# A change to a kernel

A Trainium2 kernel in Tile for eight cores. Each change is traced through the code before it is run; then its result is given, and at the end why.

## The inputs

From the reference program:

~~~python
kernel_name = 'mk_xattn_ffn_d1_seqx_r4_dc12c7'
~~~

The reference program's inputs, by name, type and shape, before any split over the cores:

~~~text
x: bfloat16 [16, 256, 512]
ctx_2048: bfloat16 [16, 256, 512]
L0_xattn_Wq: bfloat16 [512, 2048]
L0_xattn_Wk: bfloat16 [512, 2048]
L0_xattn_Wv: bfloat16 [512, 2048]
L0_xattn_Wo: bfloat16 [2048, 512]
L0_ffn_w_gate: bfloat16 [2048, 512]
L0_ffn_w_up: bfloat16 [2048, 512]
L0_ffn_w_down: bfloat16 [512, 2048]
~~~

## The kernel

This version passes the check below.

~~~python
import concourse.bass as bass
import concourse.tile as tile
from concourse import mybir
AX = ("core_a", "core_b", "hbm")
BF = mybir.dt.bfloat16
F32 = mybir.dt.float32
I32 = mybir.dt.int32
I16 = mybir.dt.int16
ALU = mybir.AluOpType
ACT = mybir.ActivationFunctionType
AXL = mybir.AxisListType
G8 = [list(range(8))]
EPS = 1e-5
def input_shard_spec():
    return {
        "x": (AX, None, None),
        "ctx_2048": (AX, None, None),
        "L0_ffn_w_gate": (AX, None),
        "L0_ffn_w_up": (AX, None),
        "L0_ffn_w_down": (None, AX),
    }
def bc(ap, axis, n):
    a = ap.unsqueeze(axis)
    shp = list(a.shape)
    shp[axis] = n
    return a.broadcast_to(shp)
def kernel(tc, ins, outs):
    nc = tc.nc
    out = outs[0]
    v, s, g, pe = nc.vector, nc.scalar, nc.gpsimd, nc.tensor
    x_d = ins["x"][:, :, :].flatten_outer_dims().rearrange("(t p) d -> p t d", p=128)
    c_d = ins["ctx_2048"][:, :, :].flatten_outer_dims().rearrange("(t p) d -> p t d", p=128)
    wq_d = ins["L0_xattn_Wq"][:, :].rearrange("(c p) n -> p c n", p=128)
    wk_d = ins["L0_xattn_Wk"][:, :].rearrange("(c p) n -> p c n", p=128)
    wv_d = ins["L0_xattn_Wv"][:, :].rearrange("(c p) n -> p c n", p=128)
    wo_d = ins["L0_xattn_Wo"][:, :].rearrange("(c p) n -> p c n", p=128)
    wg_d = ins["L0_ffn_w_gate"][:, :].rearrange("(c p) n -> p c n", p=128)
    wu_d = ins["L0_ffn_w_up"][:, :].rearrange("(c p) n -> p c n", p=128)
    wd_d = ins["L0_ffn_w_down"][:, :].rearrange("(c p) n -> p c n", p=128)
    out_d = out[:, :, :].flatten_outer_dims().rearrange("(r t p) d -> t p r d", r=8, p=128)
    with (
        tc.sbuf_pool(name="const", bufs=1) as K,
        tc.psum_pool(name="ps", bufs=1) as P,
    ):
        A = tc.sbuf_pool(name="attn", bufs=2, reuse_waits="tile")
        W = A.__enter__()
        ident = K.tile([128, 128], BF, name="ident")
        g.memset(ident[:], 0.0)
        g.affine_select(out=ident[:], in_=ident[:], compare_op=ALU.not_equal, fill=1.0, base=0,
                        pattern=[[-1, 128]], channel_multiplier=1)
        eps_pow = K.tile([128, 4], F32, name="negh")
        v.memset(eps_pow[:], -0.5)
        ctx = K.tile([128, 4, 512], BF, name="ctx")
        x = K.tile([128, 4, 512], BF, name="x")
        nc.scalar.dma_start(out=ctx[:], in_=c_d)
        nc.sync.dma_start(out=x[:], in_=x_d)
        wk, wq, wv = ([W.tile([128, 4, 512], BF, name=n, tag=n, bufs=2) for i in range(4)] for n in ("wk", "wq", "wv"))
        wo = K.tile([128, 16, 512], BF, name="wo")
        for i in range(4):
            sl = slice(i * 512, i * 512 + 512)
            nc.sync.dma_start(out=wk[i][:], in_=wk_d[:, :, sl])
            nc.sync.dma_start(out=wq[i][:], in_=wq_d[:, :, sl])
            nc.sync.dma_start(out=wv[i][:], in_=wv_d[:, :, sl])
            if i == 0:
                wraw = {}
                for n, d, shp in (("g", wg_d, [128, 2, 512]), ("u", wu_d, [128, 2, 512]), ("d", wd_d, [128, 4, 256])):
                    wraw[n] = W.tile(shp, BF, name=f"wraw_{n}", bufs=1)
                    nc.sync.dma_start(out=wraw[n][:], in_=d)
        nc.sync.dma_start(out=wo[:], in_=wo_d)
        def transpose_in(src, dst, t):
            tp = P.tile([128, 4, 128], BF, name="tp", tag="tp", bufs=2)
            for c in range(4):
                pe.transpose(tp[:, c, :], src[:, c * 128:(c + 1) * 128], ident[:])
            s.copy(out=dst[:, :, t * 128:(t + 1) * 128], in_=tp[:])
        def layernorm(src, n, mv, rstd):
            for i in range(n):
                st = W.tile([128, 6], F32, name="bnst")
                v.bn_stats(out=st[:], in_=src[i])
                v.bn_aggr(out=mv[:, i, :], in_=st[:])
            ve = W.tile([128, n], F32, name="ve")
            v.tensor_scalar(out=ve[:], in0=mv[:, :, 1], scalar1=EPS, scalar2=None, op0=ALU.add)
            g.tensor_tensor(out=rstd, in0=ve[:], in1=eps_pow[:, 0:n], op=ALU.pow)
        def block_scales(am, nb, tagp):
            e = W.tile([128, nb], F32, name=f"e_{tagp}")
            v.tensor_scalar(out=e[:].bitcast(I32), in0=am.bitcast(I32), scalar1=0x7F800000, scalar2=None,
                            op0=ALU.bitwise_and)
            sc = W.tile([128, nb], F32, name=f"sc_{tagp}")
            v.tensor_scalar(out=sc[:], in0=e[:], scalar1=2.0 ** -125, scalar2=0.25, op0=ALU.max, op1=ALU.mult)
            inv = W.tile([128, nb], F32, name=f"inv_{tagp}")
            v.reciprocal(out=inv[:], in_=sc[:])
            scb = W.tile([128, nb], BF, name=f"scb_{tagp}")
            invb = W.tile([128, nb], BF, name=f"invb_{tagp}")
            v.tensor_copy(out=scb[:], in_=sc[:])
            v.tensor_copy(out=invb[:], in_=inv[:])
            return scb, invb
        def round_mx(y, n, shift, lim, tagp):
            v.tensor_scalar(out=y, in0=y, scalar1=lim, scalar2=-lim, op0=ALU.min, op1=ALU.max)
            a = W.tile([128, n], BF, name=f"a_{tagp}")
            v.tensor_scalar(out=a[:].bitcast(I16), in0=y.bitcast(I16), scalar1=0x7F80, scalar2=None, op0=ALU.bitwise_and)
            v.tensor_scalar(out=a[:], in0=a[:], scalar1=1.0, scalar2=1.5 * 2.0 ** shift, op0=ALU.max, op1=ALU.mult)
            t = W.tile([128, n], F32, name=f"t_{tagp}", bufs=1 if n > 512 else 2)
            g.tensor_tensor(out=t[:], in0=y, in1=a[:], op=ALU.add)
            g.tensor_tensor(out=y, in0=t[:], in1=a[:], op=ALU.subtract)
        cT = K.tile([128, 4, 512], BF, name="cT")
        for t in range(4):
            transpose_in(ctx[:, t, :], cT, t)
        xT = K.tile([128, 4, 512], BF, name="xT")
        mv1 = K.tile([128, 4, 2], F32, name="mv1")
        rs1 = K.tile([128, 4], F32, name="rs1")
        layernorm([x[:, t, :] for t in range(4)], 4, mv1, rs1[:])
        for t in range(4):
            xn = W.tile([128, 512], BF, name="xn")
            v.tensor_scalar(out=xn[:], in0=x[:, t, :], scalar1=mv1[:, t, 0:1], scalar2=rs1[:, t:t + 1],
                            op0=ALU.subtract, op1=ALU.mult)
            transpose_in(xn, xT, t)
        oT = K.tile([128, 16, 512], BF, name="oT")
        def project(i):
            kT = W.tile([128, 4, 512], BF, name="kT")
            qT = W.tile([128, 4, 512], BF, name="qT")
            vv = W.tile([128, 4, 512], BF, name="vv")
            for h in range(4):
                pk = P.tile([128, 512], F32, name="mm", tag="mm", bufs=4)
                for c in range(4):
                    pe.matmul(pk[:], lhsT=wk[i][:, c, h * 128:(h + 1) * 128], rhs=cT[:, c, :], start=c == 0, stop=c == 3)
                s.copy(out=kT[:, h, :], in_=pk[:])
                pq = P.tile([128, 512], F32, name="mm", tag="mm", bufs=4)
                for c in range(4):
                    pe.matmul(pq[:], lhsT=wq[i][:, c, h * 128:(h + 1) * 128], rhs=xT[:, c, :], start=c == 0, stop=c == 3)
                v.tensor_scalar(out=qT[:, h, :], in0=pq[:], scalar1=128.0 ** -0.5, scalar2=None, op0=ALU.mult)
            for t in range(4):
                pv = P.tile([128, 512], F32, name="mm", tag="mm", bufs=4)
                for c in range(4):
                    pe.matmul(pv[:], lhsT=cT[:, c, t * 128:(t + 1) * 128], rhs=wv[i][:, c, :], start=c == 0, stop=c == 3)
                (s.copy if t % 2 else v.tensor_copy)(out=vv[:, t, :], in_=pv[:])
            return kT, qT, vv
        def attend(i, kqv):
            kT, qT, vv = kqv
            for b in range(2):
                for hh in range(2):
                    po = P.tile([128, 2, 256], F32, name="po", tag="po", bufs=1)
                    for h2 in range(2):
                        h = hh * 2 + h2
                        ps = P.tile([128, 2, 256], F32, name="mm", tag="mm", bufs=4)
                        for qt in range(2):
                            pe.matmul(ps[:, qt, :], lhsT=qT[:, h, b * 256 + qt * 128:b * 256 + qt * 128 + 128],
                                      rhs=kT[:, h, b * 256:(b + 1) * 256], start=True, stop=True)
                        nm = W.tile([128, 2], F32, name="nm", bufs=4)
                        v.tensor_reduce(out=nm[:], in_=ps[:], axis=AXL.X, op=ALU.max, negate=True)
                        pp = W.tile([128, 2, 256], BF, name="pp", bufs=3)
                        sm = W.tile([128, 2], F32, name="sm", bufs=4)
                        for qt in range(2):
                            s.activation(out=pp[:, qt, :], in_=ps[:, qt, :], func=ACT.Exp, bias=nm[:, qt:qt + 1],
                                         accum_out=sm[:, qt:qt + 1])
                        rc = W.tile([128, 2], F32, name="rc", bufs=4)
                        v.reciprocal(out=rc[:], in_=sm[:])
                        pt = P.tile([128, 2, 256], BF, name="tp", tag="tp", bufs=2)
                        for qt in range(2):
                            g.tensor_scalar(out=pp[:, qt, :], in0=pp[:, qt, :], scalar1=rc[:, qt:qt + 1], scalar2=1.0,
                                            op0=ALU.mult, op1=ALU.mult)
                            for kt in range(2):
                                pe.transpose(pt[:, kt, qt * 128:(qt + 1) * 128], pp[:, qt, kt * 128:(kt + 1) * 128], ident[:])
                        pts = W.tile([128, 2, 256], BF, name="pts", bufs=3)
                        v.tensor_copy(out=pts[:], in_=pt[:])
                        for kt in range(2):
                            pe.matmul(po[:, h2, :], lhsT=vv[:, b * 2 + kt, h * 128:(h + 1) * 128], rhs=pts[:, kt, :],
                                      start=kt == 0, stop=kt == 1)
                    hg = i * 4 + hh * 2
                    s.copy(out=oT[:, hg:hg + 2, b * 256:(b + 1) * 256], in_=po[:])
        wgall = K.tile([128, 8, 4, 256], BF, name="wgall")
        wuall = K.tile([128, 8, 4, 256], BF, name="wuall")
        wdall = K.tile([128, 8, 2, 512], BF, name="wdall")
        def quant_weight(n):
            raw = wraw[n]
            nr, nf = (2, 512) if n != "d" else (4, 256)
            nb = nf // 32
            am = W.tile([128, nr * nb], F32, name="wam")
            v.tensor_reduce(out=am[:].rearrange("p (r b) -> p r b", r=nr),
                            in_=raw[:].rearrange("p r (b j) -> p r b j", j=32), axis=AXL.X, op=ALU.max,
                            apply_absolute_value=True)
            scb, invb = block_scales(am[:], nr * nb, "w")
            y = W.tile([128, 1024], BF, name="wy", bufs=1)
            y4 = y[:].rearrange("p (r j b) -> p r j b", r=nr, j=32)
            for r in range(nr):
                v.tensor_tensor(out=y4[:, r], in0=raw[:, r, :].rearrange("p (b j) -> p j b", j=32),
                                in1=bc(invb[:, r * nb:(r + 1) * nb], 1, 32), op=ALU.mult)
            round_mx(y[:], 1024, 22, 6.0, "w")
            for r in range(nr):
                v.tensor_tensor(out=y4[:, r], in0=y4[:, r], in1=bc(scb[:, r * nb:(r + 1) * nb], 1, 32), op=ALU.mult)
            yf = y[:].rearrange("p (r f) -> p r f", r=nr)
            if n != "d":
                mine = W.tile([128, 4, 256], BF, name=f"mine_{n}", bufs=1)
                for r in range(2):
                    tp = P.tile([128, 4, 128], BF, name="tp", tag="tp", bufs=2)
                    for c in range(4):
                        pe.transpose(tp[:, c, :], yf[:, r, c * 128:(c + 1) * 128], ident[:])
                    for c in range(4):
                        v.tensor_copy(
                            out=mine[:, c, :].rearrange("p (j b) -> p b j", j=32)[:, r * 4:(r + 1) * 4, :],
                            in_=tp[:, c, :].rearrange("p (b j) -> p b j", j=32))
                dst = wgall if n == "g" else wuall
                pat = "R p c i -> S p R c i"
            else:
                mine = W.tile([128, 2, 512], BF, name="mine_d", bufs=1)
                for e in range(2):
                    tp = P.tile([128, 4, 128], BF, name="tp", tag="tp", bufs=2)
                    for c in range(4):
                        pe.transpose(tp[:, c, :], yf[:, c, e * 128:(e + 1) * 128], ident[:])
                    v.tensor_copy(out=mine[:, e, :], in_=tp[:].rearrange("p c i -> p (c i)"))
                dst = wdall
                pat = "R p e i -> S p R e i"
            with tc.collective(replica_groups=G8, shared_outs=[dst[:]], sems=1) as cc:
                inc = cc.remote_dma_broadcast_einops(dst[:], mine[:], remote_sem=cc.sems[0], repeat=pat)
                cc.wait_inc(cc.sems[0], inc, acquire=[dst[:]])
        kqv = project(0)
        for i in range(4):
            nxt = project(i + 1) if i < 3 else None
            attend(i, kqv)
            kqv = nxt
            if i < 3:
                quant_weight("gud"[i])
        A.__exit__(None, None, None)
        B = tc.sbuf_pool(name="ffn", bufs=2, reuse_waits="tile")
        W = B.__enter__()
        x1 = K.tile([128, 4, 512], F32, name="x1")
        xqT = K.tile([128, 4, 512], BF, name="xqT")
        for t in range(4):
            pw = P.tile([128, 512], F32, name="po", tag="po", bufs=1)
            for h in range(16):
                pe.matmul(pw[:], lhsT=oT[:, h, t * 128:(t + 1) * 128], rhs=wo[:, h, :], start=h == 0, stop=h == 15)
            v.tensor_tensor(out=x1[:, t, :], in0=pw[:], in1=x[:, t, :], op=ALU.add)
            mv = W.tile([128, 1, 2], F32, name="mv2")
            rs = W.tile([128, 1], F32, name="rs2")
            layernorm([x1[:, t, :]], 1, mv, rs[:])
            xn = W.tile([128, 512], BF, name="xn2")
            v.tensor_scalar(out=xn[:].rearrange("p (j b) -> p b j", j=32),
                            in0=x1[:, t, :].rearrange("p (b j) -> p b j", j=32), scalar1=mv[:, 0, 0:1], scalar2=rs[:],
                            op0=ALU.subtract, op1=ALU.mult)
            am = W.tile([128, 16], F32, name="xam")
            v.tensor_reduce(out=am[:], in_=xn[:].rearrange("p (j b) -> p b j", j=32), axis=AXL.X, op=ALU.max,
                            apply_absolute_value=True)
            scb, invb = block_scales(am[:], 16, "x")
            xv = xn[:].rearrange("p (j b) -> p j b", j=32)
            v.tensor_tensor(out=xv, in0=xv, in1=bc(invb[:], 1, 32), op=ALU.mult)
            round_mx(xn[:], 512, 20, 7.5, "x")
            v.tensor_tensor(out=xv, in0=xv, in1=bc(scb[:], 1, 32), op=ALU.mult)
            transpose_in(xn, xqT, t)
        for t in range(4):
            pd = P.tile([128, 512], F32, name="pd", tag="pd", bufs=1)
            for q in range(4):
                pg = P.tile([128, 512], F32, name="mm", tag="mm", bufs=4)
                pu = P.tile([128, 512], F32, name="mm", tag="mm", bufs=4)
                for w, p_ in ((wgall, pg), (wuall, pu)):
                    for c in range(4):
                        pe.matmul(p_[:], lhsT=xqT[:, c, t * 128:(t + 1) * 128], rhs=w[:, 2 * q:2 * q + 2, c, :],
                                  start=c == 0, stop=c == 3)
                sg = W.tile([128, 512], F32, name="sg")
                s.activation(out=sg[:], in_=pg[:], func=ACT.Silu)
                y = W.tile([128, 512], BF, name="iy", bufs=3)
                v.tensor_tensor(out=y[:], in0=pu[:], in1=sg[:], op=ALU.mult)
                am = W.tile([128, 16], F32, name="iam")
                v.tensor_reduce(out=am[:].rearrange("p (s b) -> p s b", s=2),
                                in_=y[:].rearrange("p (s j b) -> p s b j", s=2, j=32), axis=AXL.X, op=ALU.max,
                                apply_absolute_value=True)
                scb, invb = block_scales(am[:], 16, "i")
                y4 = y[:].rearrange("p (s j b) -> p s j b", s=2, j=32)
                v.tensor_tensor(out=y4, in0=y4, in1=bc(invb[:].rearrange("p (s b) -> p s b", s=2), 2, 32), op=ALU.mult)
                round_mx(y[:], 512, 20, 7.5, "i")
                v.tensor_tensor(out=y4, in0=y4, in1=bc(scb[:].rearrange("p (s b) -> p s b", s=2), 2, 32), op=ALU.mult)
                tp = P.tile([128, 4, 128], BF, name="tp", tag="tp", bufs=2)
                for c in range(4):
                    pe.transpose(tp[:, c, :], y[:, c * 128:(c + 1) * 128], ident[:])
                iT = W.tile([128, 4, 128], BF, name="iT", bufs=3)
                s.copy(out=iT[:], in_=tp[:])
                for c in range(4):
                    pe.matmul(pd[:], lhsT=iT[:, c, :], rhs=wdall[:, 2 * q + c // 2, c % 2, :],
                              start=q == 0 and c == 0, stop=q == 3 and c == 3)
            om = W.tile([128, 512], BF, name="om")
            v.tensor_tensor(out=om[:], in0=pd[:], in1=x1[:, t, :], op=ALU.add)
            ev = W.tile([128, 8, 512], BF, name="ev")
            with tc.collective(replica_groups=G8, shared_outs=[ev[:]], sems=1) as cc:
                inc = cc.remote_dma_broadcast_einops(ev[:], om[:], remote_sem=cc.sems[0], repeat="R p d -> S p R d")
                cc.wait_inc(cc.sems[0], inc, acquire=[ev[:]])
            nc.sync.dma_start(out=out_d[t], in_=ev[:])
        B.__exit__(None, None, None)
~~~

## The check

Each version is built for the chip and then run in the instruction-level simulator with its race detector on. The run must end, and the outputs must be finite and agree with the reference within bounds. A version can fail by a data race, a semaphore race, a deadlock, NaN or inf, wrong values, a read of memory that it has not written, or a refusal by the build. The simulator fills memory that was never written with NaN and refuses most reads of bytes that still belong to an earlier tile. Tile gives a tile its slot at its first write; tiles of one tag take their slots in the order in which the code first writes them, while other ready work may be reordered; a deadlock over slots is found when the kernel is built.

## Change 1, to the kernel above

~~~diff
--- before.py
+++ after.py
@@ -40,8 +40,10 @@
     out_d = out[:, :, :].flatten_outer_dims().rearrange("(r t p) d -> t p r d", r=8, p=128)
     with (
         tc.sbuf_pool(name="const", bufs=1) as K,
-        tc.psum_pool(name="ps", bufs=1) as P,
+        tc.manual_schedule(engines={mybir.EngineType.PE}),
     ):
+        PA = tc.psum_pool(name="psa", bufs=1)
+        P = PA.__enter__()
         A = tc.sbuf_pool(name="attn", bufs=2, reuse_waits="tile")
         W = A.__enter__()
         ident = K.tile([128, 128], BF, name="ident")
@@ -81,17 +83,13 @@
             v.tensor_scalar(out=ve[:], in0=mv[:, :, 1], scalar1=EPS, scalar2=None, op0=ALU.add)
             g.tensor_tensor(out=rstd, in0=ve[:], in1=eps_pow[:, 0:n], op=ALU.pow)
         def block_scales(am, nb, tagp):
-            e = W.tile([128, nb], F32, name=f"e_{tagp}")
-            v.tensor_scalar(out=e[:].bitcast(I32), in0=am.bitcast(I32), scalar1=0x7F800000, scalar2=None,
-                            op0=ALU.bitwise_and)
-            sc = W.tile([128, nb], F32, name=f"sc_{tagp}")
-            v.tensor_scalar(out=sc[:], in0=e[:], scalar1=2.0 ** -125, scalar2=0.25, op0=ALU.max, op1=ALU.mult)
-            inv = W.tile([128, nb], F32, name=f"inv_{tagp}")
-            v.reciprocal(out=inv[:], in_=sc[:])
+            e = W.tile([128, nb], I16, name=f"e_{tagp}")
+            v.tensor_scalar(out=e[:], in0=am.bitcast(I16), scalar1=0x7F80, scalar2=None, op0=ALU.bitwise_and)
             scb = W.tile([128, nb], BF, name=f"scb_{tagp}")
+            v.tensor_scalar(out=scb[:].bitcast(I16), in0=e[:], scalar1=256, scalar2=256, op0=ALU.max, op1=ALU.subtract)
             invb = W.tile([128, nb], BF, name=f"invb_{tagp}")
-            v.tensor_copy(out=scb[:], in_=sc[:])
-            v.tensor_copy(out=invb[:], in_=inv[:])
+            v.tensor_scalar(out=invb[:].bitcast(I16), in0=scb[:].bitcast(I16), scalar1=-1, scalar2=32512,
+                            op0=ALU.mult, op1=ALU.add)
             return scb, invb
         def round_mx(y, n, shift, lim, tagp):
             v.tensor_scalar(out=y, in0=y, scalar1=lim, scalar2=-lim, op0=ALU.min, op1=ALU.max)
@@ -108,64 +106,74 @@
         mv1 = K.tile([128, 4, 2], F32, name="mv1")
         rs1 = K.tile([128, 4], F32, name="rs1")
         layernorm([x[:, t, :] for t in range(4)], 4, mv1, rs1[:])
+        xns = []
         for t in range(4):
-            xn = W.tile([128, 512], BF, name="xn")
+            xn = W.tile([128, 512], BF, name="xn", bufs=4)
             v.tensor_scalar(out=xn[:], in0=x[:, t, :], scalar1=mv1[:, t, 0:1], scalar2=rs1[:, t:t + 1],
                             op0=ALU.subtract, op1=ALU.mult)
-            transpose_in(xn, xT, t)
+            xns.append(xn)
         oT = K.tile([128, 16, 512], BF, name="oT")
-        def project(i):
+        def proj_items(i):
             kT = W.tile([128, 4, 512], BF, name="kT")
             qT = W.tile([128, 4, 512], BF, name="qT")
             vv = W.tile([128, 4, 512], BF, name="vv")
-            for h in range(4):
-                pk = P.tile([128, 512], F32, name="mm", tag="mm", bufs=4)
-                for c in range(4):
-                    pe.matmul(pk[:], lhsT=wk[i][:, c, h * 128:(h + 1) * 128], rhs=cT[:, c, :], start=c == 0, stop=c == 3)
-                s.copy(out=kT[:, h, :], in_=pk[:])
-                pq = P.tile([128, 512], F32, name="mm", tag="mm", bufs=4)
-                for c in range(4):
-                    pe.matmul(pq[:], lhsT=wq[i][:, c, h * 128:(h + 1) * 128], rhs=xT[:, c, :], start=c == 0, stop=c == 3)
-                v.tensor_scalar(out=qT[:, h, :], in0=pq[:], scalar1=128.0 ** -0.5, scalar2=None, op0=ALU.mult)
-            for t in range(4):
-                pv = P.tile([128, 512], F32, name="mm", tag="mm", bufs=4)
-                for c in range(4):
-                    pe.matmul(pv[:], lhsT=cT[:, c, t * 128:(t + 1) * 128], rhs=wv[i][:, c, :], start=c == 0, stop=c == 3)
-                (s.copy if t % 2 else v.tensor_copy)(out=vv[:, t, :], in_=pv[:])
-            return kT, qT, vv
-        def attend(i, kqv):
-            kT, qT, vv = kqv
-            for b in range(2):
-                for hh in range(2):
-                    po = P.tile([128, 2, 256], F32, name="po", tag="po", bufs=1)
-                    for h2 in range(2):
-                        h = hh * 2 + h2
-                        ps = P.tile([128, 2, 256], F32, name="mm", tag="mm", bufs=4)
-                        for qt in range(2):
-                            pe.matmul(ps[:, qt, :], lhsT=qT[:, h, b * 256 + qt * 128:b * 256 + qt * 128 + 128],
-                                      rhs=kT[:, h, b * 256:(b + 1) * 256], start=True, stop=True)
-                        nm = W.tile([128, 2], F32, name="nm", bufs=4)
-                        v.tensor_reduce(out=nm[:], in_=ps[:], axis=AXL.X, op=ALU.max, negate=True)
-                        pp = W.tile([128, 2, 256], BF, name="pp", bufs=3)
-                        sm = W.tile([128, 2], F32, name="sm", bufs=4)
-                        for qt in range(2):
-                            s.activation(out=pp[:, qt, :], in_=ps[:, qt, :], func=ACT.Exp, bias=nm[:, qt:qt + 1],
-                                         accum_out=sm[:, qt:qt + 1])
-                        rc = W.tile([128, 2], F32, name="rc", bufs=4)
-                        v.reciprocal(out=rc[:], in_=sm[:])
-                        pt = P.tile([128, 2, 256], BF, name="tp", tag="tp", bufs=2)
-                        for qt in range(2):
-                            g.tensor_scalar(out=pp[:, qt, :], in0=pp[:, qt, :], scalar1=rc[:, qt:qt + 1], scalar2=1.0,
-                                            op0=ALU.mult, op1=ALU.mult)
-                            for kt in range(2):
-                                pe.transpose(pt[:, kt, qt * 128:(qt + 1) * 128], pp[:, qt, kt * 128:(kt + 1) * 128], ident[:])
-                        pts = W.tile([128, 2, 256], BF, name="pts", bufs=3)
-                        v.tensor_copy(out=pts[:], in_=pt[:])
-                        for kt in range(2):
-                            pe.matmul(po[:, h2, :], lhsT=vv[:, b * 2 + kt, h * 128:(h + 1) * 128], rhs=pts[:, kt, :],
-                                      start=kt == 0, stop=kt == 1)
-                    hg = i * 4 + hh * 2
-                    s.copy(out=oT[:, hg:hg + 2, b * 256:(b + 1) * 256], in_=po[:])
+            def kq(w, src, dst, h, sc):
+                def f():
+                    p_ = P.tile([128, 512], F32, name="mm", tag="mm", bufs=2)
+                    for c in range(4):
+                        pe.matmul(p_[:], lhsT=w[:, c, h * 128:(h + 1) * 128], rhs=src[:, c, :], start=c == 0, stop=c == 3)
+                    s.mul(out=dst[:, h, :], in_=p_[:], mul=sc)
+                return f
+            def vf(t):
+                def f():
+                    p_ = P.tile([128, 512], F32, name="mm", tag="mm", bufs=2)
+                    for c in range(4):
+                        pe.matmul(p_[:], lhsT=cT[:, c, t * 128:(t + 1) * 128], rhs=wv[i][:, c, :], start=c == 0, stop=c == 3)
+                    s.copy(out=vv[:, t, :], in_=p_[:])
+                return f
+            k = [kq(wk[i], cT, kT, h, 1.0) for h in range(4)]
+            q = [kq(wq[i], xT, qT, h, 128.0 ** -0.5) for h in range(4)]
+            w = [vf(t) for t in range(4)]
+            return (kT, qT, vv), k, q, w
+        class Unit:
+            pass
+        def stage_s(u):
+            kT, qT, vv = kqv[u.i]
+            ps = P.tile([128, 2, 256], F32, name="s", tag="s", bufs=3)
+            for qt in range(2):
+                pe.matmul(ps[:, qt, :], lhsT=qT[:, u.h, u.b * 256 + qt * 128:u.b * 256 + qt * 128 + 128],
+                          rhs=kT[:, u.h, u.b * 256:(u.b + 1) * 256], start=True, stop=True)
+            nm = W.tile([128, 2], F32, name="nm", bufs=4)
+            v.tensor_reduce(out=nm[:], in_=ps[:], axis=AXL.X, op=ALU.max, negate=True)
+            u.pp = W.tile([128, 2, 256], BF, name="pp", bufs=4)
+            sm = W.tile([128, 2], F32, name="sm", bufs=4)
+            for qt in range(2):
+                s.activation(out=u.pp[:, qt, :], in_=ps[:, qt, :], func=ACT.Exp, bias=nm[:, qt:qt + 1],
+                             accum_out=sm[:, qt:qt + 1])
+            rc = W.tile([128, 2], F32, name="rc", bufs=4)
+            v.reciprocal(out=rc[:], in_=sm[:])
+            for qt in range(2):
+                g.tensor_scalar(out=u.pp[:, qt, :], in0=u.pp[:, qt, :], scalar1=rc[:, qt:qt + 1], scalar2=1.0,
+                                op0=ALU.mult, op1=ALU.mult)
+        def stage_t(u):
+            pt = P.tile([128, 2, 256], BF, name="tp", tag="tp", bufs=2)
+            for qt in range(2):
+                for kt in range(2):
+                    pe.transpose(pt[:, kt, qt * 128:(qt + 1) * 128], u.pp[:, qt, kt * 128:(kt + 1) * 128], ident[:])
+            u.pts = W.tile([128, 2, 256], BF, name="pts", bufs=3)
+            v.tensor_copy(out=u.pts[:], in_=pt[:])
+        po_cur = [None]
+        def stage_v(u):
+            vv = kqv[u.i][2]
+            if u.h % 2 == 0:
+                po_cur[0] = P.tile([128, 2, 256], F32, name="po", tag="po", bufs=1)
+            po = po_cur[0]
+            for kt in range(2):
+                pe.matmul(po[:, u.h % 2, :], lhsT=vv[:, u.b * 2 + kt, u.h * 128:(u.h + 1) * 128], rhs=u.pts[:, kt, :],
+                          start=kt == 0, stop=kt == 1)
+            if u.h % 2:
+                hg = u.i * 4 + u.h - 1
+                s.copy(out=oT[:, hg:hg + 2, u.b * 256:(u.b + 1) * 256], in_=po[:])
         wgall = K.tile([128, 8, 4, 256], BF, name="wgall")
         wuall = K.tile([128, 8, 4, 256], BF, name="wuall")
         wdall = K.tile([128, 8, 2, 512], BF, name="wdall")
@@ -173,12 +181,12 @@
             raw = wraw[n]
             nr, nf = (2, 512) if n != "d" else (4, 256)
             nb = nf // 32
-            am = W.tile([128, nr * nb], F32, name="wam")
+            am = W.tile([128, nr * nb], BF, name="wam")
             v.tensor_reduce(out=am[:].rearrange("p (r b) -> p r b", r=nr),
                             in_=raw[:].rearrange("p r (b j) -> p r b j", j=32), axis=AXL.X, op=ALU.max,
                             apply_absolute_value=True)
             scb, invb = block_scales(am[:], nr * nb, "w")
-            y = W.tile([128, 1024], BF, name="wy", bufs=1)
+            y = W.tile([128, 1024], BF, name="wy", bufs=3)
             y4 = y[:].rearrange("p (r j b) -> p r j b", r=nr, j=32)
             for r in range(nr):
                 v.tensor_tensor(out=y4[:, r], in0=raw[:, r, :].rearrange("p (b j) -> p j b", j=32),
@@ -189,7 +197,7 @@
             yf = y[:].rearrange("p (r f) -> p r f", r=nr)
             if n != "d":
                 mine = W.tile([128, 4, 256], BF, name=f"mine_{n}", bufs=1)
-                for r in range(2):
+                def tr(r):
                     tp = P.tile([128, 4, 128], BF, name="tp", tag="tp", bufs=2)
                     for c in range(4):
                         pe.transpose(tp[:, c, :], yf[:, r, c * 128:(c + 1) * 128], ident[:])
@@ -201,33 +209,28 @@
                 pat = "R p c i -> S p R c i"
             else:
                 mine = W.tile([128, 2, 512], BF, name="mine_d", bufs=1)
-                for e in range(2):
+                def tr(e):
                     tp = P.tile([128, 4, 128], BF, name="tp", tag="tp", bufs=2)
                     for c in range(4):
                         pe.transpose(tp[:, c, :], yf[:, c, e * 128:(e + 1) * 128], ident[:])
                     v.tensor_copy(out=mine[:, e, :], in_=tp[:].rearrange("p c i -> p (c i)"))
                 dst = wdall
                 pat = "R p e i -> S p R e i"
-            with tc.collective(replica_groups=G8, shared_outs=[dst[:]], sems=1) as cc:
-                inc = cc.remote_dma_broadcast_einops(dst[:], mine[:], remote_sem=cc.sems[0], repeat=pat)
-                cc.wait_inc(cc.sems[0], inc, acquire=[dst[:]])
-        kqv = project(0)
-        for i in range(4):
-            nxt = project(i + 1) if i < 3 else None
-            attend(i, kqv)
-            kqv = nxt
-            if i < 3:
-                quant_weight("gud"[i])
-        A.__exit__(None, None, None)
-        B = tc.sbuf_pool(name="ffn", bufs=2, reuse_waits="tile")
-        W = B.__enter__()
+            def send():
+                with tc.collective(replica_groups=G8, shared_outs=[dst[:]], sems=1) as cc:
+                    inc = cc.remote_dma_broadcast_einops(dst[:], mine[:], remote_sem=cc.sems[0], repeat=pat)
+                    cc.wait_inc(cc.sems[0], inc, acquire=[dst[:]])
+            return [lambda: tr(0), lambda: (tr(1), send())]
         x1 = K.tile([128, 4, 512], F32, name="x1")
         xqT = K.tile([128, 4, 512], BF, name="xqT")
-        for t in range(4):
-            pw = P.tile([128, 512], F32, name="po", tag="po", bufs=1)
-            for h in range(16):
-                pe.matmul(pw[:], lhsT=oT[:, h, t * 128:(t + 1) * 128], rhs=wo[:, h, :], start=h == 0, stop=h == 15)
-            v.tensor_tensor(out=x1[:, t, :], in0=pw[:], in1=x[:, t, :], op=ALU.add)
+        pws = {}
+        def wo_part(t, hs):
+            if t not in pws:
+                pws[t] = P.tile([128, 512], F32, name="mm", tag="mm", bufs=2)
+            for h in hs:
+                pe.matmul(pws[t][:], lhsT=oT[:, h, t * 128:(t + 1) * 128], rhs=wo[:, h, :], start=h == 0, stop=h == 15)
+        def ln2(t):
+            v.tensor_tensor(out=x1[:, t, :], in0=pws[t][:], in1=x[:, t, :], op=ALU.add)
             mv = W.tile([128, 1, 2], F32, name="mv2")
             rs = W.tile([128, 1], F32, name="rs2")
             layernorm([x1[:, t, :]], 1, mv, rs[:])
@@ -235,7 +238,7 @@
             v.tensor_scalar(out=xn[:].rearrange("p (j b) -> p b j", j=32),
                             in0=x1[:, t, :].rearrange("p (b j) -> p b j", j=32), scalar1=mv[:, 0, 0:1], scalar2=rs[:],
                             op0=ALU.subtract, op1=ALU.mult)
-            am = W.tile([128, 16], F32, name="xam")
+            am = W.tile([128, 16], BF, name="xam")
             v.tensor_reduce(out=am[:], in_=xn[:].rearrange("p (j b) -> p b j", j=32), axis=AXL.X, op=ALU.max,
                             apply_absolute_value=True)
             scb, invb = block_scales(am[:], 16, "x")
@@ -243,42 +246,123 @@
             v.tensor_tensor(out=xv, in0=xv, in1=bc(invb[:], 1, 32), op=ALU.mult)
             round_mx(xn[:], 512, 20, 7.5, "x")
             v.tensor_tensor(out=xv, in0=xv, in1=bc(scb[:], 1, 32), op=ALU.mult)
-            transpose_in(xn, xqT, t)
+            return xn
+        kqv = {}
+        kqv[0], k, q, w = proj_items(0)
+        k[0](), k[1]()
         for t in range(4):
-            pd = P.tile([128, 512], F32, name="pd", tag="pd", bufs=1)
-            for q in range(4):
-                pg = P.tile([128, 512], F32, name="mm", tag="mm", bufs=4)
-                pu = P.tile([128, 512], F32, name="mm", tag="mm", bufs=4)
-                for w, p_ in ((wgall, pg), (wuall, pu)):
-                    for c in range(4):
-                        pe.matmul(p_[:], lhsT=xqT[:, c, t * 128:(t + 1) * 128], rhs=w[:, 2 * q:2 * q + 2, c, :],
-                                  start=c == 0, stop=c == 3)
-                sg = W.tile([128, 512], F32, name="sg")
-                s.activation(out=sg[:], in_=pg[:], func=ACT.Silu)
-                y = W.tile([128, 512], BF, name="iy", bufs=3)
-                v.tensor_tensor(out=y[:], in0=pu[:], in1=sg[:], op=ALU.mult)
-                am = W.tile([128, 16], F32, name="iam")
-                v.tensor_reduce(out=am[:].rearrange("p (s b) -> p s b", s=2),
-                                in_=y[:].rearrange("p (s j b) -> p s b j", s=2, j=32), axis=AXL.X, op=ALU.max,
-                                apply_absolute_value=True)
-                scb, invb = block_scales(am[:], 16, "i")
-                y4 = y[:].rearrange("p (s j b) -> p s j b", s=2, j=32)
-                v.tensor_tensor(out=y4, in0=y4, in1=bc(invb[:].rearrange("p (s b) -> p s b", s=2), 2, 32), op=ALU.mult)
-                round_mx(y[:], 512, 20, 7.5, "i")
-                v.tensor_tensor(out=y4, in0=y4, in1=bc(scb[:].rearrange("p (s b) -> p s b", s=2), 2, 32), op=ALU.mult)
-                tp = P.tile([128, 4, 128], BF, name="tp", tag="tp", bufs=2)
+            transpose_in(xns[t], xT, t)
+        q[0](), q[1](), w[0](), w[1]()
+        units = []
+        for i in range(4):
+            for b in range(2):
+                for h in range(4):
+                    u = Unit()
+                    u.i, u.b, u.h = i, b, h
+                    units.append(u)
+        fill = [k[2], q[2], k[3], q[3], w[2], w[3]]
+        stage_s(units[0]), stage_s(units[1])
+        wprep = {}
+        for n, u in enumerate(units):
+            if n % 8 == 0 and u.i < 3:
+                kqv[u.i + 1], k, q, w = proj_items(u.i + 1)
+                fill += [k[0], q[0], k[1], q[1], w[0], w[1], k[2], q[2], k[3], q[3], w[2], w[3]]
+                wprep["gud"[u.i]] = quant_weight("gud"[u.i])
+            if n == 24:
+                fill += [lambda hs=hs, t=t: wo_part(t, hs) for hs in (range(0, 4), range(4, 8), range(8, 12)) for t in (0, 1)]
+            if n + 2 < 32:
+                stage_s(units[n + 2])
+            left = 8 - n % 8
+            take = -(-len(fill) // left)
+            for _ in range(take // 2 + take % 2):
+                fill.pop(0)()
+            stage_t(u)
+            for _ in range(take // 2):
+                fill.pop(0)()
+            if n in (10, 11):
+                wprep["g"].pop(0)()
+            if n in (15, 16):
+                wprep["u"].pop(0)()
+            if n in (21, 22):
+                wprep["d"].pop(0)()
+            stage_v(u)
+            if n == 29:
+                wo_part(0, range(12, 16)), wo_part(1, range(12, 16))
+        xn2 = {}
+        xn2[0] = ln2(0)
+        xn2[1] = ln2(1)
+        wo_part(2, range(16))
+        xn2[2] = ln2(2)
+        wo_part(3, range(16))
+        xn2[3] = ln2(3)
+        transpose_in(xn2[0], xqT, 0)
+        transpose_in(xn2[1], xqT, 1)
+        A.__exit__(None, None, None)
+        PA.__exit__(None, None, None)
+        PB = tc.psum_pool(name="psb", bufs=1, reuse_waits="tile")
+        P = PB.__enter__()
+        B = tc.sbuf_pool(name="ffn", bufs=2, reuse_waits="tile")
+        W = B.__enter__()
+        ys = {}
+        its = {}
+        pds = {}
+        def ffn_g(n):
+            t, q = divmod(n, 4)
+            pg = P.tile([128, 512], F32, name="gu", tag="gu", bufs=4)
+            pu = P.tile([128, 512], F32, name="gu", tag="gu", bufs=4)
+            for w, p_ in ((wgall, pg), (wuall, pu)):
                 for c in range(4):
-                    pe.transpose(tp[:, c, :], y[:, c * 128:(c + 1) * 128], ident[:])
-                iT = W.tile([128, 4, 128], BF, name="iT", bufs=3)
-                s.copy(out=iT[:], in_=tp[:])
-                for c in range(4):
-                    pe.matmul(pd[:], lhsT=iT[:, c, :], rhs=wdall[:, 2 * q + c // 2, c % 2, :],
-                              start=q == 0 and c == 0, stop=q == 3 and c == 3)
-            om = W.tile([128, 512], BF, name="om")
-            v.tensor_tensor(out=om[:], in0=pd[:], in1=x1[:, t, :], op=ALU.add)
-            ev = W.tile([128, 8, 512], BF, name="ev")
-            with tc.collective(replica_groups=G8, shared_outs=[ev[:]], sems=1) as cc:
-                inc = cc.remote_dma_broadcast_einops(ev[:], om[:], remote_sem=cc.sems[0], repeat="R p d -> S p R d")
-                cc.wait_inc(cc.sems[0], inc, acquire=[ev[:]])
-            nc.sync.dma_start(out=out_d[t], in_=ev[:])
+                    pe.matmul(p_[:], lhsT=xqT[:, c, t * 128:(t + 1) * 128], rhs=w[:, 2 * q:2 * q + 2, c, :],
+                              start=c == 0, stop=c == 3)
+            sg = W.tile([128, 512], F32, name="sg", bufs=3)
+            s.activation(out=sg[:], in_=pg[:], func=ACT.Silu)
+            y = W.tile([128, 512], BF, name="iy", bufs=5)
+            v.tensor_tensor(out=y[:], in0=pu[:], in1=sg[:], op=ALU.mult)
+            am = W.tile([128, 16], BF, name="iam", bufs=4)
+            v.tensor_reduce(out=am[:].rearrange("p (s b) -> p s b", s=2),
+                            in_=y[:].rearrange("p (s j b) -> p s b j", s=2, j=32), axis=AXL.X, op=ALU.max,
+                            apply_absolute_value=True)
+            scb, invb = block_scales(am[:], 16, "i")
+            y4 = y[:].rearrange("p (s j b) -> p s j b", s=2, j=32)
+            v.tensor_tensor(out=y4, in0=y4, in1=bc(invb[:].rearrange("p (s b) -> p s b", s=2), 2, 32), op=ALU.mult)
+            round_mx(y[:], 512, 20, 7.5, "i")
+            v.tensor_tensor(out=y4, in0=y4, in1=bc(scb[:].rearrange("p (s b) -> p s b", s=2), 2, 32), op=ALU.mult)
+            ys[n] = y
+        def ffn_t(n):
+            tp = P.tile([128, 4, 128], BF, name="tp", tag="tp", bufs=2)
+            for c in range(4):
+                pe.transpose(tp[:, c, :], ys[n][:, c * 128:(c + 1) * 128], ident[:])
+            its[n] = W.tile([128, 4, 128], BF, name="iT", bufs=3)
+            s.copy(out=its[n][:], in_=tp[:])
+        def ffn_d(n):
+            t, q = divmod(n, 4)
+            if q == 0:
+                pds[t] = P.tile([128, 512], F32, name="pd", tag="pd", bufs=2)
+            for c in range(4):
+                pe.matmul(pds[t][:], lhsT=its[n][:, c, :], rhs=wdall[:, 2 * q + c // 2, c % 2, :],
+                          start=q == 0 and c == 0, stop=q == 3 and c == 3)
+            if q == 3:
+                nsp = 2 if t == 3 else 1
+                wd = 512 // nsp
+                for e in range(nsp):
+                    sl = slice(e * wd, e * wd + wd)
+                    om = W.tile([128, wd], BF, name="om", tag="om", bufs=3)
+                    v.tensor_tensor(out=om[:], in0=pds[t][:, sl], in1=x1[:, t, sl], op=ALU.add)
+                    ev = W.tile([128, 8, wd], BF, name="ev", tag="ev", bufs=3)
+                    with tc.collective(replica_groups=G8, shared_outs=[ev[:]], sems=1) as cc:
+                        inc = cc.remote_dma_broadcast_einops(ev[:], om[:], remote_sem=cc.sems[0], repeat="R p d -> S p R d")
+                        cc.wait_inc(cc.sems[0], inc, acquire=[ev[:]])
+                    nc.sync.dma_start(out=out_d[t][:, :, sl], in_=ev[:])
+        ffn_g(0), ffn_g(1)
+        transpose_in(xn2[2], xqT, 2)
+        ffn_g(2)
+        transpose_in(xn2[3], xqT, 3)
+        for n in range(17):
+            if n + 3 < 16:
+                ffn_g(n + 3)
+            if n < 16:
+                ffn_t(n)
+            if n >= 1:
+                ffn_d(n - 1)
         B.__exit__(None, None, None)
+        PB.__exit__(None, None, None)
~~~

### Trace

**1. Hunks in order.**
- The single PSUM pool becomes `PA`, and `tc.manual_schedule(engines={mybir.EngineType.PE})` fixes the PE order.
- `block_scales` moves to int16 bit arithmetic on a bf16 `am`.
- `xn` goes to four buffers, and its transposes move later.
- `project` and `attend` become closures from `proj_items`, plus `stage_s`, `stage_t` and `stage_v`. The PSUM tags are now mm 2, s 3, tp 2, po 1.
- `quant_weight` returns two closures; `wam` is BF and `wy` has three buffers.
- The Wo work is split into `wo_part` (tag mm) and `ln2`.
- A 32-unit loop drains a `fill` list.
- `A` and `PA` are closed, then `PB` (gu 4, tp 2, pd 2) and `B` are opened. The FFN is pipelined, and its last output is split in two.

**2. PSUM banks.** A `[128, 512]` F32 tile is 2048 bytes, one bank. `PA` holds 2+3+2+1 = 8 banks and `PB` holds 4+2+2 = 8. The Trainium skill's PSUM page gives eight banks per partition, so each pool fits on its own. `PA.__exit__` precedes `PB`, so the two are not stacked.

**3. Scale arithmetic.** `e = am & 0x7F80` keeps the exponent field E·128. `max 256, subtract 256` gives (E−2)·128, which is the old factor 0.25. `scb * -1 + 32512` gives (254−(E−2))·128, the exponent of the reciprocal. All values are below 2^15, and the Trainium skill's VectorE page says integers are exact below 2^24. At E ≤ 2, `scb` is 0 and `invb` is 2^127, both finite; for a zero block the products are 0. The reduce into bf16 takes a maximum of bf16 inputs, so no rounding arises. No wrong value comes from here.

**4. SBUF space.** Pool K: `ctx`, `x`, `cT`, `xT` 16384; `wo`, `oT` 32768; three gathered weights 49152; `x1` 8192; `xqT` 4096; small tiles 320. Sum 110912. Pool A, large tiles: wk/wq/wv 24576, wraw 6144, xn 4096, kT/qT/vv 24576, pp 4096, pts 3072, wy 6144, a_w 4096, t_w 4096, mine 6144, xn2 2048, a_x 2048, t_x 4096. Sum 95232. Together 206144 of about 212992 bytes, leaving 6848 for the small `[128, n]` tiles. Their raw sizes come to roughly 2 KiB, so the pools fit unless padding is heavy.

**5. Start of the unit loop.** Are the heads that `stage_s` reads already projected? The emitted order is `k[0](), k[1]()`, the xT transposes, then `q[0](), q[1](), w[0](), w[1]()`. So for i = 0, `kT` and `qT` hold heads 0 and 1 only, and `vv` holds t = 0 and 1. The rest waits in `fill = [k[2], q[2], k[3], q[3], w[2], w[3]]`. Next comes `stage_s(units[0]), stage_s(units[1])`. These are (b 0, h 0) and (b 0, h 1), and their data exist.

**6. Trip n = 0.** `n % 8 == 0`, so `proj_items(1)` adds 12 entries and `fill` has 18. None is called at that point. Then `if n + 2 < 32: stage_s(units[n + 2])` runs on unit 2, which is i = 0, b = 0, h = 2. It emits matmuls with `lhsT=qT[:, u.h, ...]` and `rhs=kT[:, u.h, ...]` at head 2. Who has written `kT[:, 2, :]` and `qT[:, 2, :]`? Only `k[2]` and `q[2]` write them, and both are still in `fill`. The pops come below: `take = -(-18 // 8)` = 3, so two calls (`k[2]`, `q[2]`) follow `stage_s`, and one (`k[3]`) follows `stage_t`. The read therefore precedes its writer in the code.

**7. Can reordering rescue it?** Dependencies follow code order, so the later `s.mul(out=dst[:, h, :], ...)` into head 2 becomes a write after that read and has to wait for it. PE is also under manual order, so the matmuls of `k[2]` come after the score matmuls. The slot of `kT` is the first of its tag in pool A, and no earlier tile or pool wrote those bytes. The matmul takes bytes that were never written.

**8. Trip n = 1.** `stage_s(units[3])` needs head 3. Three entries were popped at n = 0: `k[2]`, `q[2]`, `k[3]`. `q[3]` is popped after this `stage_s`, so `qT[:, 3, :]` is also read unwritten. This is a second instance of the same fault.

**9. Middle trips.** The counts popped are 3, 3, 2, 2, 2, 2, 2, 2 over n = 0..7. At n = 6, unit 8 (i = 1, h = 0) needs entries 6 and 7, and 14 are done. At n = 7, unit 9 needs entries 8 and 9, and 16 are done. At n = 8 all 18 are done. For `stage_v(units[4])`, `w[2]` and `w[3]` are entries 4 and 5, done by n = 1. Later rounds pop 2, 2, 2, 2, 1, 1, 1, 1, so unit 16 at n = 14 finds 10 done. The fault is limited to the prologue of i = 0.

**10. Wo tail.** The six `wo_part` entries are popped one per trip over n = 24..29. The last is popped before `wo_part(0, range(12, 16))` at n = 29. Tokens of t = 0, 1 need b = 0 of heads 12..15, copied at n = 25 and 27. `pws[0]` and `pws[1]` hold both mm slots with no other mm user, until `ln2` frees them for t = 2, 3. There is no slot cycle here.

**11. `xn2` slots and lifetime.** `ln2` takes `xn` from `W` with two buffers. `xn2[2]` needs `xn2[0]` freed by `transpose_in(xn2[0], xqT, 0)`, which on PE follows `wo_part(3, ...)`; that part needs only the add of `ln2(1)`. No cycle forms. However, `A.__exit__` is called before `transpose_in(xn2[2], xqT, 2)` and `transpose_in(xn2[3], xqT, 3)`, which read tiles of the closed pool. If tags are laid out in order of creation, `xn2` lies above the roughly 48 KiB that `B` takes, so its bytes may survive. Whether the builder objects is not shown in the printed lines. This stays a possible second fault.

**12. FFN tail.** `ffn_g(0), ffn_g(1)` fill four gu slots, and `ffn_g(2)` waits on the Silu and the multiply of unit 0, which need no later PE work if B's tiles lie clear of `xn2`. `ys` has five buffers with at most four live. The final split gives `ev` as `[128, 8, 256]`, matching `out_d[t][:, :, sl]`. Nothing more is found there.

**13. Weighing.** The certain fault, on every schedule, is the score matmul of unit 2 at n = 0, reading head 2 of `qT` and `kT` before anything writes them. Unit 3 repeats it for `qT`. The read of `xn2` after its pool closes is possible but less certain. The forecast is a failure by a read of never-written memory.

Verdict before the run: it reads memory that it has not written, or goes out of bounds (chance of passing: 3 in 100).

### Result

The version deadlocked.

~~~text
concourse.bass_interp.DeadlockException: Deadlock detected!
Tile gu_1661 (needed by I-1663, InstMatmult from kernel.py::315) is waiting for a slot of tag 'gu' (without tag= or offset=, a tile's tag is its name) of pool 'psb' (bufs=4); all of that tag's slots are held by gu_1593, gu_1594, gu_1624, gu_1625.
If the tiles on a line above must be live at the same time, raise bufs= for their tag or give some of them another tag.
Core 0, ins I-1585, BassTilePoolBoundary (release boundary of pool attn) from kernel.py::300 deadlocked waiting for instruction I-1695, InstMatmult from kernel.py::75 to complete in instruction I-1585
Core 0, ins I-1585, BassTilePoolBoundary (release boundary of pool attn) from kernel.py::300 deadlocked waiting for instruction I-1696, InstMatmult from kernel.py::75 to complete in instruction I-1585
Core 0, ins I-1585, BassTilePoolBoundary (release boundary of pool attn) from kernel.py::300 deadlocked waiting for instruction I-2743, BassTileRelease from test.py::544 to start in instruction I-1585
Core 0, ins I-1590, BassTilePoolBoundary (alloc boundary of pool ffn) from kernel.py::305 deadlocked waiting for instruction I-1585, BassTilePoolBoundary (release boundary of pool attn) from kernel.py::300 to start in instruction I-1590
Core 0, ins I-1604, InstActivation from kernel.py::318 deadlocked waiting for instruction I-1590, BassTilePoolBoundary (alloc boundary of pool ffn) from kernel.py::305 to complete in instruction I-1604
Core 0, ins I-1606, InstTensorTensor from kernel.py::320 deadlocked waiting for instruction I-1590, BassTilePoolBoundary (alloc boundary of pool ffn) from kernel.py::305 to complete in instruction I-1606
Core 0, ins I-1606, InstTensorTensor from /op
~~~

## Trying a fix

The printed lines close a cycle. `gu_1661`, written by I-1663 in `ffn_g(2)`, needs a slot held by the four tiles of `ffn_g(0), ffn_g(1)`. Their readers I-1604 and I-1606 write pool `ffn`, whose boundary I-1590 waits for `attn`'s I-1585. That waits for I-1695 and I-1696, line 75: by their place, transposes of `xn2[3]`. Manual PE order puts these after `ffn_g(2)`. The change set this off by leaving two `xn2` transposes behind `A.__exit__`; the message is cut after I-1606. `xn2` must outlive `attn`, so two slots move to `K`, keeping the interleaving. Separately, steps 6 and 8 hold: units 2 and 3 read heads before their writers, so `k[2]` and `q[2]` go before the loop.

~~~diff
--- before.py
+++ after.py
@@ -235,5 +235,5 @@
             rs = W.tile([128, 1], F32, name="rs2")
             layernorm([x1[:, t, :]], 1, mv, rs[:])
-            xn = W.tile([128, 512], BF, name="xn2")
+            xn = K.tile([128, 512], BF, name="xn2", bufs=2)
             v.tensor_scalar(out=xn[:].rearrange("p (j b) -> p b j", j=32),
                             in0=x1[:, t, :].rearrange("p (b j) -> p b j", j=32), scalar1=mv[:, 0, 0:1], scalar2=rs[:],
@@ -253,5 +253,5 @@
         for t in range(4):
             transpose_in(xns[t], xT, t)
-        q[0](), q[1](), w[0](), w[1]()
+        q[0](), q[1](), w[0](), w[1](), k[2](), q[2]()
         units = []
         for i in range(4):
@@ -261,5 +261,5 @@
                     u.i, u.b, u.h = i, b, h
                     units.append(u)
-        fill = [k[2], q[2], k[3], q[3], w[2], w[3]]
+        fill = [k[3], q[3], w[2], w[3]]
         stage_s(units[0]), stage_s(units[1])
         wprep = {}
~~~

No tile of `attn` is then read by PE work behind its exit, so the boundary no longer waits for PE work behind `ffn_g(2)`. The 2048 bytes only move from pool A to K. `fill` starts with 16 entries, two per trip: `k[3]` and `q[3]` precede unit 3, and unit 8 finds 12 done. `xn2[2]` waits for an earlier transpose, without a cycle. A fault in the split `ev` or pool reuse may still show. Chance of passing: 77 in 100.

The patched version passed the check.

The pass confirms that the pool cycle is gone and that the new order of heads is accepted; the patched version was not run on a chip. It cures the fault for the check. Moving `k[2]` and `q[2]` ahead of unit 0 gives up two fillers, and no run tested that hunk alone. The last two transposes before `A.__exit__` would be another place, at the cost of their interleaving with `ffn_g`.

## Why change 1 failed

The message shows that opening pool ffn waits for the release of all of attn, so an attn tile's last reader holds back every first write to an ffn tile. Before the change `xn2` belonged to `B`, and each transpose ran within its own loop trip.

The second fault has its own rule: a read depends only on writes that stand before it in the code. In the original, `project` wrote all four heads before `attend` read any.

On a chip. The build stops while the instructions are being ordered, so no program exists and nothing reaches a chip.

The trace in hindsight. Step 11 found the place, "`A.__exit__` is called before" the last two transposes, but weighed whether the bytes survive, left open whether the builder objects, and did not treat the pool's exit as a wait. Step 12 then let unit 0 proceed "if B's tiles lie clear of `xn2`", an assumed condition. The rest was in the printed code: `manual_schedule` on PE, `bufs=4` for gu, two gu tiles per `ffn_g`, and a transpose of an attn tile after the third call. Walking that PE order with the pool release as a wait gives the cycle.

Step 13 ranked the score read first, though a slot deadlock is found when the kernel is built, before any simulated read. Steps 6 to 8 read the code correctly, but no run showed that fault by itself, and the patched version no longer has it. The counts in steps 2 and 9 hold for the failing version, and so do the sums in step 4. Only step 4's "roughly 2 KiB" for the small tiles is too high: their raw sizes come to about 1 KiB, which does not change its conclusion.

To carry over. When a change moves readers of a pool's tiles past that pool's exit, treat the release as a wait for those readers. Then walk the manually ordered PE queue to see whether an instruction ahead of them needs a slot that only work in the next pool can free.
